# Moving the routing-weight arithmetic and its scatter to slots out of the run-up to the expert stage and into the first expert step

A Trainium2 kernel in raw Bass, reviewed for correctness before it was run.

## The reference

~~~python
import numpy as np
import jax
import jax.numpy as jnp
def _softmax(x, axis=-1):
    return jax.nn.softmax(x, axis=axis)
def _gelu(x):
    return jax.nn.gelu(x, approximate=True)
def _silu(x):
    return jax.nn.silu(x)
def _sigmoid(x):
    return jax.nn.sigmoid(x)
def _layernorm(x, axis=-1, eps=1e-05):
    m = jnp.mean(x, axis=axis, keepdims=True)
    v = jnp.var(x, axis=axis, keepdims=True)
    return (x - m) / jnp.sqrt(v + eps)
def _scatter_add(tgt, idx, src, axis=0):
    return tgt.at[idx].add(src)
def _segment_sum(src, seg, n):
    return jax.ops.segment_sum(src, seg, n)
kernel_name = 'mk_flamingo_gated_d1_seqx_r4_724227'
def setup_inputs(seed: int=0):
    np.random.seed(seed)
    _w = jnp.asarray
    def _rec_inputs():
        import jax
        import jax.numpy as jnp
        _rk = jax.random.key(seed)
        x = -0.000125 + 0.9999 * jax.random.normal(jax.random.fold_in(_rk, 1), (4, 512, 512), jnp.float32)
        _lenS = 512 - jax.random.randint(jax.random.fold_in(_rk, 7), (4,), 0, max(1, 512 // 4) + 1, jnp.int32)
        _lenS2 = 512 - jax.random.randint(jax.random.fold_in(_rk, 8), (4,), 0, max(1, 512 // 4) + 1, jnp.int32)
        itok_BxS_13_99985 = jax.random.randint(jax.random.fold_in(_rk, 11), (4, 512), 13, 99986, jnp.int32)
        _ctx_2048P = jax.random.normal(jax.random.fold_in(_rk, 12), (4, 16, 512), jnp.float32)
        _ctx_2048c = jax.random.dirichlet(jax.random.fold_in(_rk, 512), 0.3 * jnp.ones((16,), jnp.float32), (4, 512))
        _ctx_2048t = jnp.einsum('bsk,bkd->bsd', _ctx_2048c, _ctx_2048P)
        _ctx_2048t = _ctx_2048t * jax.lax.rsqrt(jnp.mean(jnp.square(_ctx_2048t)) + 1e-12) * 0.953939
        ctx_2048 = 6.82029e-06 + 0.0200006 * (_ctx_2048t + 0.3 * jax.random.normal(jax.random.fold_in(_rk, 612), (4, 512, 512), jnp.float32))
        _g = jax.random.normal(jax.random.fold_in(_rk, 9001), (2, 1), jnp.float32)
        _g = jnp.sign(_g) * jnp.maximum(jnp.abs(_g), 1.0) + (_g == 0) * 1.0
        g_xattn = _g[0]
        g_ffn = _g[1]
        return (x, itok_BxS_13_99985, ctx_2048, g_xattn, g_ffn)
    x, itok_BxS_13_99985, ctx_2048, g_xattn, g_ffn = _rec_inputs()
    def _L0_xattn_setup():
        import jax, jax.numpy as jnp
        import numpy as np
        B, S, D = (4, 1024, 512)
        E = 4
        F = 2048 // E
        VOCAB = 25000
        key = jax.random.key(seed)
        k1, k2, k3, k4, k5 = jax.random.split(key, 5)
        hidden_states = jax.random.normal(k1, (B, S, D), dtype=jnp.float32)
        token_ids = jax.random.randint(k2, (B, S), 0, VOCAB, dtype=jnp.int64)
        Wg = jax.random.normal(k3, (E, F, D), dtype=jnp.float32) * 0.02
        Wu = jax.random.normal(k4, (E, F, D), dtype=jnp.float32) * 0.02
        Wd = jax.random.normal(k5, (E, D, F), dtype=jnp.float32) * 0.02
        return {'hidden_states': hidden_states, 'token_ids': token_ids, 'Wg': Wg, 'Wu': Wu, 'Wd': Wd}
    _L0_xattn_all = _L0_xattn_setup()
    _L0_xattn_in = {k: v for k, v in _L0_xattn_all.items() if k in ()}
    del _L0_xattn_all
    def _L0_ffn_setup():
        import jax, jax.numpy as jnp
        import numpy as np
        E = 16
        K = 2
        D = 512
        I = 352
        CAP = 256
        VOCAB = 32320
        key = jax.random.key(seed)
        ks = jax.random.split(key, 11)
        B, S = (4, 256)
        sd = 1.0 / np.sqrt(D)
        si = 1.0 / np.sqrt(I)
        return {'x': jax.random.normal(ks[0], (B, S, D), jnp.float32), 'input_ids': jax.random.randint(ks[1], (B, S), 0, VOCAB, dtype=jnp.int64), 'gate_w': jax.random.normal(ks[2], (E, D), jnp.float32) * sd, 'gate_b': jax.random.normal(ks[3], (E,), jnp.float32) * 0.01, 'W1': jax.random.normal(ks[4], (E, I, D), jnp.float32) * sd, 'W3': jax.random.normal(ks[5], (E, I, D), jnp.float32) * sd, 'W2': jax.random.normal(ks[6], (E, D, I), jnp.float32) * si, 'Ws1': jax.random.normal(ks[7], (I, D), jnp.float32) * sd, 'Ws3': jax.random.normal(ks[8], (I, D), jnp.float32) * sd, 'Ws2': jax.random.normal(ks[9], (D, I), jnp.float32) * si}
    _L0_ffn_all = _L0_ffn_setup()
    _L0_ffn_in = {k: v for k, v in _L0_ffn_all.items() if k in ('input_ids', 'gate_w', 'gate_b', 'W1', 'W3', 'W2', 'Ws1', 'Ws3', 'Ws2')}
    del _L0_ffn_all
    return {'x': x, 'itok_BxS_13_99985': itok_BxS_13_99985, 'ctx_2048': ctx_2048, 'g_xattn': g_xattn, 'g_ffn': g_ffn, 'L0_ffn_input_ids': _L0_ffn_in['input_ids'], 'L0_ffn_gate_w': _L0_ffn_in['gate_w'], 'L0_ffn_gate_b': _L0_ffn_in['gate_b'], 'L0_ffn_W1': _L0_ffn_in['W1'], 'L0_ffn_W3': _L0_ffn_in['W3'], 'L0_ffn_W2': _L0_ffn_in['W2'], 'L0_ffn_Ws1': _L0_ffn_in['Ws1'], 'L0_ffn_Ws3': _L0_ffn_in['Ws3'], 'L0_ffn_Ws2': _L0_ffn_in['Ws2']}
def reference(x, itok_BxS_13_99985, ctx_2048, g_xattn, g_ffn, L0_ffn_input_ids, L0_ffn_gate_w, L0_ffn_gate_b, L0_ffn_W1, L0_ffn_W3, L0_ffn_W2, L0_ffn_Ws1, L0_ffn_Ws3, L0_ffn_Ws2):
    import jax
    import jax.numpy as jnp
    def _L0_xattn_ref(hidden_states, token_ids, Wg, Wu, Wd):
        import jax, jax.numpy as jnp
        import numpy as np
        B, S, D = (4, 1024, 512)
        E = 4
        F = 2048 // E
        VOCAB = 25000
        tokens_per_expert = VOCAB // E
        tid = jnp.clip(token_ids, 0, VOCAB - 1)
        expert_ids = jnp.minimum(tid // tokens_per_expert, E - 1)
        out = jnp.zeros_like(hidden_states)
        for e in range(E):
            g = jax.nn.silu(jnp.einsum('bsd,fd->bsf', hidden_states, Wg[e]))
            u = jnp.einsum('bsd,fd->bsf', hidden_states, Wu[e])
            y = jnp.einsum('bsf,df->bsd', g * u, Wd[e])
            out = jnp.where((expert_ids == e)[..., None], y, out)
        return out
    def _L0_ffn_ref(x, input_ids, gate_w, gate_b, W1, W3, W2, Ws1, Ws3, Ws2):
        import jax, jax.numpy as jnp
        import numpy as np
        E = 16
        K = 2
        D = 512
        I = 352
        CAP = 256
        VOCAB = 32320
        shape = x.shape
        xt = x.reshape(-1, D)
        T = xt.shape[0]
        logits = xt.astype(jnp.float32) @ gate_w.astype(jnp.float32).T
        scores = jnp.sqrt(jax.nn.softplus(logits))
        _, idx = jax.lax.top_k(scores + gate_b, K)
        w = jnp.take_along_axis(scores, idx, axis=1)
        w = w / jnp.sum(w, axis=1, keepdims=True)
        e = idx.reshape(-1)
        onehot = jax.nn.one_hot(e, E, dtype=jnp.int32)
        pos = jnp.sum(onehot * (jnp.cumsum(onehot, axis=0) - 1), axis=1)
        valid = pos < CAP
        posc = jnp.where(valid, pos, 0)
        x_pairs = jnp.repeat(xt, K, axis=0)
        x_pairs = jnp.where(valid[:, None], x_pairs, 0.0)
        buf = jnp.zeros((E, CAP, D), xt.dtype).at[e, posc].add(x_pairs)
        g = jnp.einsum('ecd,eid->eci', buf, W1).astype(jnp.float32)
        u = jnp.einsum('ecd,eid->eci', buf, W3).astype(jnp.float32)
        h = (jax.nn.silu(g) * u).astype(xt.dtype)
        out = jnp.einsum('eci,edi->ecd', h, W2)
        y_pairs = out[e, posc] * (w.reshape(-1) * valid)[:, None]
        y = y_pairs.reshape(T, K, D).sum(axis=1)
        gs = jax.nn.silu((xt @ Ws1.T).astype(jnp.float32))
        us = (xt @ Ws3.T).astype(jnp.float32)
        shared = (gs * us).astype(xt.dtype) @ Ws2.T
        return (y + shared).astype(x.dtype).reshape(shape)
    x = x + jnp.tanh(g_xattn[0]) * _L0_xattn_ref(_layernorm(x, axis=-1), itok_BxS_13_99985, ctx_2048, ctx_2048, ctx_2048)
    x = x + jnp.tanh(g_ffn[0]) * _L0_ffn_ref(_layernorm(x, axis=-1), L0_ffn_input_ids, L0_ffn_gate_w, L0_ffn_gate_b, L0_ffn_W1, L0_ffn_W3, L0_ffn_W2, L0_ffn_Ws1, L0_ffn_Ws3, L0_ffn_Ws2)
    return x
_drawn_inputs = setup_inputs
def setup_inputs(seed=0):
    import zlib
    import numpy as np
    out = dict(_drawn_inputs(seed))
    spreads = {}
    factors = {}
    for name, (base, spread) in spreads.items():
        noise = np.random.default_rng([zlib.crc32(name.encode()), seed]).standard_normal(out[name].shape)
        drawn = base * np.exp(spread * noise) if base else spread * noise
        out[name] = jnp.asarray(drawn.astype(out[name].dtype))
    for name, factor in factors.items():
        out[name] = (out[name] * factor).astype(out[name].dtype)
    return out
~~~

## The kernel before

This version passed the check below.

Parts that the change does not touch are left out, as marked.

~~~python
import numpy as np
import concourse.bass as bass
from concourse import mybir
from contextlib import ExitStack
F32 = mybir.dt.float32
F32R = mybir.dt.float32r
BF16 = mybir.dt.bfloat16
I32 = mybir.dt.int32
ALU = mybir.AluOpType
ACT = mybir.ActivationFunctionType
AX = mybir.AxisListType
P = 128
TOK, D = 2048, 512
KD = D // P
NJ = TOK // P
E1, VOCAB1 = 4, 25000
NT = NJ + E1 - 1
E2, CAP = 16, 256
I_MLP = 352
NI = 3
IP = NI * P
LOG0 = I_MLP - 2 * P
TB = 4
NB = NJ // TB
BT = TB * P
NA = CAP // P
NQ = E2 * NA
EPS = 1e-5
PAD = TOK
C_ID, C_TRI, C_ONE, C_IOTA = 0, P, 2 * P, 3 * P
C_TOKP, C_TOKJ = 4 * P, 4 * P + NJ
C_KEEP = C_TOKJ + NJ
C_EM = C_KEEP + E2 * NJ
C_SPARE = C_EM + E2
C_END = C_SPARE + NQ
def constants():
# ... lines 37 to 44 left out
    c[:, C_EM:C_EM + E2] = np.arange(E2) - E2
    c[:, C_SPARE:C_SPARE + NQ] = np.arange(P)[:, None] + P * (np.arange(NQ) % NA)[None, :]
    return c
def gated_layer(nc, x, ids, ctx_t, gates, w13, w2, gate_b, const, out):
    stack = ExitStack()
    with stack:
        def sb(name, shape, dt=F32):
            return stack.enter_context(nc.sbuf_tensor(name, shape, dt))
        def sem(name):
            return stack.enter_context(nc.semaphore(name))
        xh = nc.dram_tensor("xh", (TOK, 2 * D), F32).ap()
# ... lines 56 to 58 left out
        PC = KD * IP
        assert PC == NI * D
        SW = 3 * PC
        CX = E1 * KD * D
        slot0 = sb("slot0", [P, 2 * SW], F32R)
        arena = sb("arena", [P, 2 * CX + 4 * KD * P], F32R)
        SLOT = [(slot0[:, 0:SW], slot0[:, SW:2 * SW]),
# ... lines 66 to 70 left out
        A_LO = SW + 2 * PC
        A_HID = A_LO + KD * BT
        A_HI = A_HID + 4 * NI * BT
# ... lines 74 to 83 left out
        gate_in = sb("gate_in", [P, 2])
        tg = sb("tg", [P, 2])
        tok_i = sb("tok_i", [P, NJ], I32)
        bias_b = sb("bias_b", [P, E2])
        small = sb("small", [P, 32 * NJ])
        big = [sb(f"big{n}", [P, NJ, E2]) for n in range(7)]
        qhot = sb("qhot", [P, 2 * NJ * 4 * NQ], BF16)
        small_i = sb("small_i", [P, 6 * NJ], I32)
        cnt_i = sb("cnt_i", [P, 2, E1], I32)
        idx1 = sb("idx1", [P, NT, 2], I32)
        tile_e = sb("tile_e", [P, NT], I32)
        idx2 = sb("idx2", [P, NQ, 2], I32)
        w_slot = sb("w_slot", [P, NQ])
        cur = sb("cur", [P, 8], I32)
        front = sb("front", [P, 4, D])
# ... lines 99 to 111 left out
        onehot = [front[:, 2 * k:2 * k + 2, :].rearrange("p a d -> p (a d)").bitcast(BF16)
                  .rearrange("p (b n) -> p b n", n=P) for k in range(2)]
        q_tok = [qhot[:, 0:NJ * 2 * NQ].rearrange("p (b n) -> p b n", b=NJ),
                 log_sb[:, :].bitcast(BF16).rearrange("p (b n) -> p b n", b=NJ)]
        q_w = [qhot[:, (2 + 3 * k) * NJ * NQ:(5 + 3 * k) * NJ * NQ].rearrange("p (b n) -> p b n", b=NJ) for k in range(2)]
        def bank(name):
            return stack.enter_context(nc.psum_tensor(name, [P, 512], F32))
        psT = [bank(f"psT{n}") for n in range(2)]
        psG = [bank(f"psG{n}") for n in range(4)]
        psY = [bank(f"psY{n}") for n in range(2)]
        in_const, in_ids, in_gates, in_bias = (sem(n) for n in ("in_const", "in_ids", "in_gates", "in_bias"))
# ... lines 123 to 132 left out
        r2_tot, r2_pre, r2_hot, r2_src, r2_idx = (sem(f"r2_{n}") for n in ("tot", "pre", "hot", "src", "idx"))
        r2_whot, r2_wsrc, r2_w = (sem(f"r2_{n}") for n in ("whot", "wsrc", "w"))
        xa_idx, xb_idx, xh_idx = sem("xa_idx"), sem("xb_idx"), sem("xh_idx")
        xa_here = [sem(f"xa_here{n}") for n in range(2)]
# ... lines 137 to 158 left out
        EARLY = NJ - 2
# ... lines 160 to 248 left out
        def _(pool):
# ... lines 250 to 258 left out
            def low_ctx(e):
                pool.wait_ge(ctx_hi_done, e + 1)
                pool.wait_ge(ctx_lo_done, e)
                c = slice(e * KD * D, (e + 1) * KD * D)
                pool.tensor_tensor(ctx_lo[:, c], ctx_raw(e), as_f32(ctx_hi[:, c]), ALU.subtract).then_inc(ctx_lo_done, 1)
            def step(t, par, known):
                if have(known, 0):
# ... lines 266 to 334 left out
        def _(act):
            act.wait_ge(in_gates, 16)
            act.activation(tg[:, :], gate_in[:, :], ACT.Tanh).then_inc(tg_ready, 1)
            act.activation(s_sb[:, D:D + 2], gate_in[:, :], ACT.Silu)
            for e in range(E1):
# ... lines 340 to 344 left out
            def step(t, par, known):
# ... lines 346 to 348 left out
                if have(known, 0):
                    act.wait_ge(p_ps, t + 1)
                    if had(known, 0):
                        act.wait_ge(gu_ready, t)
                    act.activation(s_sb[:, 0:D], psG[0][:, :], ACT.Silu).then_inc(s_ready, 1)
                if have(known, 1):
                    act.wait_ge(hT_ps, t + 2)
# ... lines 356 to 376 left out
            def silu(n):
                b, c = SEQ[n]
                act.wait_ge(up_ps, n + 1)
                if n:
                    act.wait_ge(hid_ready, n)
                act.activation(s_sb[:, 0:BT], psG[2 * (n % 2)][:, :], ACT.Silu).then_inc(silu_ready, 1)
                if c == 2:
                    if b:
                        act.wait_ge(log_ps, b)
                    else:
                        act.wait_ge(spare_sent, 16 * NA)
                    act.activation(log_sb[:, :], psG[2 * (n % 2)][:, :], ACT.Copy).then_inc(log_copied, 1)
            def high(n):
                b, c = SEQ[n]
# ... lines 391 to 397 left out
            def rows(j):
                act.wait_ge(y2_ps, j + 1)
                if j >= 2:
                    act.wait_ge(o_ready, j - 1)
                act.activation(ys[:, j % 2, :], psY[j % 2][:, :], ACT.Copy, scale=tg[:, 1:2]).then_inc(y2_copied, 1)
            def router(n, dst, src, f, **kw):
                act.wait_ge(soft_in, n)
# ... lines 405 to 437 left out
            def rows3(e, first):
                if first:
                    act.wait_ge(r2_w, 1)
                for a in range(NA):
                    act.wait_ge(y3_ps, e * NA + a + 1)
                    if not first:
                        act.wait_ge(added[a], e * 16)
                    act.activation(ys[:, a, :], psY[a][:, :], ACT.Copy,
                                   scale=w_slot[:, bass.ds(e * NA + a, 1)]).then_inc(y3_ready, 1)
            def step(e, r, known):
                more = known is None or known + 1 < E2
                def silu(c):
                    act.wait_ge(up3_ps, e * NI + c + 1)
                    if known != 0 and c == 0:
                        act.wait_ge(hid3, e * NI)
                    act.activation(s_sb[:, c * CAP:(c + 1) * CAP], psG[c][:, 0:CAP], ACT.Silu).then_inc(silu3, 1)
                def high(c):
                    act.wait_ge(hid3, e * NI + c + 1)
# ... lines 456 to 481 left out
        def _(dve):
# ... lines 483 to 495 left out
            def low_ctx(e):
                dve.wait_ge(ctx_hi_done, e + 1)
                c = slice(e * KD * D, (e + 1) * KD * D)
                dve.tensor_tensor(ctx_lo[:, c], ctx_raw(e), as_f32(ctx_hi[:, c]), ALU.subtract).then_inc(ctx_lo_done, 1)
            dve.wait_ge(in_ids, 16)
            link(dve.tensor_copy(S(0), tok_i[:, :]))
            for e in range(1, E1):
                link(dve.tensor_scalar(S(e), S(0), float(VOCAB1 // E1 * e), None, ALU.is_ge))
            link(dve.tensor_scalar(S(4), S(1), -1.0, 1.0, ALU.mult, ALU.add))
            link(dve.tensor_tensor(S(5, 2), S(1, 2), S(2, 2), ALU.subtract))
            link(dve.tensor_copy(S(7), S(3)))
            dve.wait_ge(in_const, 16)
# ... lines 508 to 514 left out
            link(dve.tensor_tensor_scan(S(14)[:, 0:E1], ones[:, 0:E1], S(13)[:, 0:E1], 0.0, ALU.mult, ALU.add))
            link(dve.tensor_tensor(S(15)[:, 0:E1], S(14)[:, 0:E1], S(13)[:, 0:E1], ALU.subtract))
            link(dve.tensor_tensor(S(16)[:, 0:E1], S(15)[:, 0:E1], psY[0][:, 0:E1], ALU.add))
            link(dve.tensor_tensor(S(17, E1).rearrange("p (e j) -> p e j", e=E1), run, over(S(16)[:, 0:E1], NJ), ALU.add))
            link(dve.tensor_tensor(S(21, E1), S(17, E1), S(4, E1), ALU.mult))
            link(dve.tensor_reduce(S(25), S(21, E1).rearrange("p (e j) -> p j e", e=E1), AX.X, ALU.add))
            link(dve.tensor_scalar(SI(0), S(25), -1.0, None, ALU.add))
            link(dve.tensor_scalar(SI(1), SI(0), P - 1, None, ALU.bitwise_and))
# ... lines 523 to 525 left out
            q = q_tok[0]
            link(dve.tensor_tensor(q_w[0][:, :, 0:NT], along(iota[:, 0:NT], NJ), over(S(27), NT), ALU.is_equal))
            dve.tensor_tensor(q[:, :, 0:NT], q_w[0][:, :, 0:NT], over(tok_part[0], NT), ALU.mult)
            dve.tensor_tensor(q[:, :, NT:2 * NT], q_w[0][:, :, 0:NT], over(tok_part[1], NT), ALU.mult).then_inc(r1_hot, 1)
            link(dve.tensor_scalar(S(28, 2)[:, 0:NT], iota[:, 0:NT], float(P), S(14)[:, 0:1], ALU.mult, ALU.is_ge))
            for e in range(1, E1 - 1):
# ... lines 532 to 543 left out
            NEWTON = 11
            def step(t, par, known):
                one, two = have(known, 2), have(known, -2)
                if two:
# ... lines 548 to 551 left out
                    if known is None or known >= 4:
                        dve.wait_ge(xh_sent[par], landed(t - 4, par))
                    dve.scalar_tensor_tensor(xh_sb[:, par, 0:D], psY[0][:, :], tg[:, 0:1], xb[:, par, :],
                                             ALU.mult, ALU.add).then_inc(x1_ready, 1)
                def low_h():
                    dve.wait_ge(hT_hi, t + 2)
                    dve.tensor_tensor(hT[1], psT[0][:, :], as_f32(hT[0]), ALU.subtract).then_inc(hT_lo, 1)
                def gate():
                    dve.wait_ge(s_ready, t + 1)
                    if had(known, 0):
                        dve.wait_ge(gT_ps, t)
                    dve.tensor_tensor(gu[:, 0:D], s_sb[:, 0:D], psG[0][:, :], ALU.mult).then_inc(gu_ready, 1)
                if known == FIRST + 1:
                    low_h()
# ... lines 566 to 568 left out
                def low_g():
                    if have(known, -1):
                        dve.wait_ge(gT_hi, t)
                        dve.tensor_tensor(gT[1], psT[1][:, :], as_f32(gT[0]), ALU.subtract).then_inc(gT_lo, 1)
                cs = slice(0 if one else 1, 2 if two else 1)
                i = None
# ... lines 575 to 586 left out
                if one or two:
# ... lines 588 to 601 left out
                    V, Y, T, R, B = (nwt[:, m, cs] for m in range(5))
# ... lines 603 to 616 left out
                if have(known, 0) and known != 0:
                    gate()
                if have(known, 1) and known not in (FIRST + 1, 0):
                    low_h()
            def NORMS(k, known):
                return k + 1
            stage1(dve, step)
            def split(s, c, r):
                dve.wait_ge(w_hi[c], s + 1)
                dve.tensor_tensor(piece(SLOT[r][1], c), raw[:, c, :], as_f32(piece(SLOT[r][0], c)),
                                  ALU.subtract).then_inc(w_lo[c], 1)
            for c in range(3):
                split(0, c, 0)
            def transposed(j):
                dve.wait_ge(bT_hi, j + 1)
                b = bl[(j // TB) % 2]
                s = slice((j % TB) * P, (j % TB + 1) * P)
                dve.tensor_tensor(b[1][:, :, s], chunks(psT[j % 2][:, :]), as_f32(b[0][:, :, s]),
                                  ALU.subtract).then_inc(bT_lo, 1)
            def gate(n):
                dve.wait_ge(silu_ready, n + 1)
                if n:
                    dve.wait_ge(hid_hi, n)
                    dve.wait_ge(hid_lo, n)
                dve.tensor_tensor(gu[:, 0:BT], s_sb[:, 0:BT], psG[2 * (n % 2) + 1][:, :], ALU.mult).then_inc(hid_ready, 1)
            def low(n):
                b, c = SEQ[n]
                dve.wait_ge(hid_hi, n + 1)
                s = slice(c * BT, (c + 1) * BT)
                dve.tensor_tensor(hid[:, b % 2, 1, s], gu[:, 0:BT], as_f32(hid[:, b % 2, 0, s]),
                                  ALU.subtract).then_inc(hid_lo, 1)
            def hidden(n):
                gate(n)
                low(n)
            def take_logits(b):
                dve.wait_ge(log_ps, b + 1)
                src = psY[1][:, :].rearrange("p (j n) -> p j n", j=TB)[:, :, LOG0:LOG0 + E2]
                dve.tensor_copy(logits[:, b * TB:(b + 1) * TB, :], src).then_inc(log_ready, 1)
            for j in range(TB):
                transposed(j)
            for b in range(2):
                for i in range(NI):
                    hidden(NI * b + i)
                    if i == 1:
                        take_logits(b)
                    if i < 2:
                        for j in (TB * (b + 1) + 2 * i, TB * (b + 1) + 2 * i + 1):
                            transposed(j)
                if b == 0:
                    split(1, 0, 1)
                    split(1, 1, 1)
            for j in range(TB * (NB - 1), NJ):
                transposed(j)
            hidden(2 * NI)
            hidden(2 * NI + 1)
            take_logits(NB - 2)
            take_logits(NB - 1)
            B = [x_[:, :, :] for x_ in big]
            L = logits[:, :, :]
            dve.wait_ge(log_ready, NB)
            dve.scalar_tensor_tensor(B[0], L, -1.0, L, ALU.mult, ALU.max).then_inc(soft_in, 1)
            dve.wait_ge(soft, 1)
            dve.tensor_scalar(B[2], B[1], 1.0, None, ALU.add).then_inc(soft_in, 1)
            dve.wait_ge(soft_in, 2)
            link(dve.tensor_scalar(B[4], B[2], -1.0, None, ALU.add))
            link(dve.tensor_scalar(B[0], B[4], 1e-30, None, ALU.max))
            link(dve.reciprocal(B[0], B[0]))
            link(dve.tensor_tensor(B[0], B[0], B[1], ALU.mult))
            link(dve.scalar_tensor_tensor(B[4], B[4], 0.0, B[1], ALU.is_equal, ALU.mult))
            link(dve.scalar_tensor_tensor(B[4], L, 0.0, B[4], ALU.max, ALU.add))
            dve.wait_ge(soft, 2)
            link(dve.tensor_tensor(B[6], B[3], B[0], ALU.mult))
            dve.tensor_tensor(B[3], B[6], B[4], ALU.add).then_inc(soft_in, 1)
            dve.wait_ge(soft, 3)
            hidden(2 * NI + 2)
            dve.wait_ge(in_bias, 16)
            link(dve.tensor_tensor(B[0], B[5], along(bias_b[:, :], NJ), ALU.add))
            em = along(cst[:, C_EM:C_EM + E2], NJ)
            pick = [B[1], B[2]]
            for k in range(2):
                m, i = S(k), S(2 + k)
                link(dve.tensor_reduce(m, B[0], AX.X, ALU.max))
                link(dve.tensor_tensor(B[3], B[0], over(m, E2), ALU.is_equal))
                link(dve.tensor_tensor(B[3], B[3], em, ALU.mult))
                link(dve.tensor_reduce(i, B[3], AX.X, ALU.min))
                link(dve.tensor_tensor(pick[k], em, over(i, E2), ALU.is_equal))
                if k == 0:
                    hidden(2 * NI + 3)
                    link(dve.scalar_tensor_tensor(B[0], pick[0], -3e38, B[0], ALU.mult, ALU.add))
            by_e = B[3].rearrange("p j e -> p (j e)").rearrange("p (e j) -> p j e", e=E2)
            link(dve.tensor_tensor(by_e, pick[0], pick[1], ALU.add))
            flat = [b_.rearrange("p j e -> p (j e)") for b_ in B]
            link(dve.tensor_tensor_scan(flat[4], cst[:, C_KEEP:C_KEEP + E2 * NJ], flat[3], 0.0, ALU.mult, ALU.add))
            count = flat[4].rearrange("p (e j) -> p e j", e=E2)
            dve.tensor_copy(S(4), count[:, :, NJ - 1]).then_inc(r2_tot, 1)
            hidden(2 * NI + 4)
            for k in range(2):
                link(dve.tensor_tensor(B[6], pick[k], B[5], ALU.mult))
                link(dve.tensor_reduce(S(5 + k), B[6], AX.X, ALU.add))
            link(dve.tensor_tensor(S(7), S(5), S(6), ALU.add))
            link(dve.reciprocal(S(7), S(7)))
            for k in range(2):
                link(dve.scalar_tensor_tensor(S(5 + k), S(5 + k), tg[:, 1:2], S(7), ALU.mult, ALU.mult))
            hidden(NB * NI - 1)
            dve.wait_ge(r2_pre, 1)
            link(dve.tensor_tensor(flat[0].rearrange("p (e j) -> p e j", e=E2), count, over(psT[0][:, 0:E2], NJ), ALU.add))
            pos = flat[0].rearrange("p (e j) -> p j e", e=E2)
            for k in range(2):
                link(dve.tensor_tensor(B[6], pick[k], pos, ALU.mult))
                link(dve.tensor_reduce(S(8 + k), B[6], AX.X, ALU.add))
            link(dve.scalar_tensor_tensor(S(10, 2), S(2, 2), float(CAP), S(8, 2), ALU.mult, ALU.add))
            link(dve.tensor_scalar(SI(0, 2), S(10, 2), float(E2 * CAP - 1), None, ALU.add))
            link(dve.tensor_scalar(SI(2, 2), SI(0, 2), P - 1, None, ALU.bitwise_and))
            link(dve.tensor_scalar(SI(4, 2), SI(0, 2), 7, None, ALU.arith_shift_right))
            link(dve.tensor_copy(S(12, 4), SI(2, 4)))
            link(dve.tensor_scalar(S(16, 2), S(8, 2), float(CAP), 1024.0, ALU.is_gt, ALU.mult))
            link(dve.tensor_tensor(S(14, 2), S(14, 2), S(16, 2), ALU.add))
            qn = [along(iota[:, 0:NQ], NJ), [over(S(14 + k), NQ) for k in range(2)]]
            for k in range(2):
                dve.tensor_tensor(onehot[k], along(iota, NJ), over(S(12 + k), P), ALU.is_equal)
                q, tile = q_tok[k], q_w[k][:, :, 0:NQ]
                link(dve.tensor_tensor(tile, qn[0], qn[1][k], ALU.is_equal))
                for m in range(2):
                    i = dve.tensor_tensor(q[:, :, m * NQ:(m + 1) * NQ], tile, over(tok_part[m], NQ), ALU.mult)
                i.then_inc(r2_hot, 1)
            short = S(22, 2)[:, 0:NJ].bitcast(BF16)
            rest = S(5, 2)
            for m in range(3):
                link(dve.tensor_copy(short, rest))
                link(dve.tensor_copy(S(24 + 2 * m, 2), short))
                if m < 2:
                    link(dve.tensor_tensor(S(30, 2), rest, S(24 + 2 * m, 2), ALU.subtract))
                    rest = S(30, 2)
            dve.wait_ge(r2_src, 1)
            U = [S(n, 2) for n in (16, 18, 20, 22)]
            link(dve.tensor_copy(U[3], psT[1][:, 0:NQ]))
            link(dve.tensor_tensor(U[3], psT[1][:, NQ:2 * NQ], U[3], ALU.add))
            link(dve.tensor_scalar(U[0], U[3], 0.0, None, ALU.is_equal))
            link(dve.tensor_scalar(U[1], U[3], 2.0, 2.0 * PAD + 1, ALU.mult, ALU.add))
            link(dve.scalar_tensor_tensor(idx2[:, :, 0], U[0], -2.0 * PAD, U[1], ALU.mult, ALU.add))
            link(dve.tensor_tensor(U[2], U[0], cst[:, C_SPARE:C_SPARE + NQ], ALU.mult))
            dve.scalar_tensor_tensor(idx2[:, :, 1], U[3], float(PAD), U[2], ALU.add, ALU.add).then_inc(r2_idx, 1)
            for k in range(2):
                for m in (2, 1, 0):
                    w = over(S(24 + 2 * m, 2)[:, k * NJ:(k + 1) * NJ], NQ)
                    i = dve.tensor_tensor(q_w[k][:, :, m * NQ:(m + 1) * NQ], q_w[k][:, :, 0:NQ], w, ALU.mult)
                i.then_inc(r2_whot, 1)
            def gathered(e):
                for a in range(NA):
                    dve.wait_ge(g_hi, e * NA + a + 1)
                    s = slice(a * P, (a + 1) * P)
                    dve.tensor_tensor(bl[0][1][:, :, s], chunks(psT[a][:, :]), as_f32(bl[0][0][:, :, s]),
                                      ALU.subtract).then_inc(g_lo, 1)
            def step(e, r, known):
                more = known is None or known + 1 < E2
                def gate(c):
                    s = slice(c * CAP, (c + 1) * CAP)
                    dve.wait_ge(silu3, e * NI + c + 1)
                    if known != 0 and c == 0:
                        dve.wait_ge(hid3_lo, e * NI)
                    dve.tensor_tensor(gu[:, s], s_sb[:, s], psG[c][:, CAP:2 * CAP], ALU.mult).then_inc(hid3, 1)
                def low(c):
                    s = slice(c * CAP, (c + 1) * CAP)
                    dve.wait_ge(hid3_hi, e * NI + c + 1)
                    dve.tensor_tensor(hid[:, r, 1, s], gu[:, s], as_f32(hid[:, r, 0, s]), ALU.subtract).then_inc(hid3_lo, 1)
                if more:
                    split(e + 2, 1, r)
                gate(0)
                split(e + 1, 2, 1 - r)
                low(0)
                gate(1)
                low(1)
                gate(2)
                if more:
                    gathered(e + 1)
                low(2)
                if known is None or known + 3 <= E2:
                    split(e + 3, 0, 1 - r)
            gathered(0)
            split(2, 0, 0)
            dve.wait_ge(r2_wsrc, 1)
            link(dve.tensor_copy(U[0], psG[3][:, 0:NQ]))
            link(dve.tensor_tensor(U[1], psG[3][:, NQ:2 * NQ], U[0], ALU.add))
            dve.tensor_tensor(w_slot[:, :], psG[3][:, 2 * NQ:3 * NQ], U[1], ALU.add).then_inc(r2_w, 1)
            stage3(dve, step)
        @block.tensor
        def _(pe):
            def product(ps, left, right, n, total):
                for m, (a, b) in enumerate(((0, 0), (0, 1), (1, 0))):
                    ins = pe.matmul(ps, left[a], right[b], start=n == 0 and m == 0, stop=n == total - 1 and m == 2)
                return ins
            def transpose4(ps, src):
                for k in range(KD):
                    ins = pe.transpose(ps[:, k * P:(k + 1) * P], src[:, k * P:(k + 1) * P], ident)
                return ins
            pe.wait_ge(in_const, 16)
            pe.wait_ge(r1_tot, 1)
            pe.matmul(psY[0][:, 0:E1], tri, S12(small)[:, 0:E1], start=True, stop=True)
            pe.matmul(psY[0][:, E1:2 * E1], ones, S12(small)[:, 0:E1], start=True, stop=True).then_inc(r1_pre, 1)
            pe.wait_ge(r1_hot, 1)
            for j in range(NJ):
                ins = pe.matmul(psY[1][:, 0:2 * NT], onehot[0][:, j, :], q_tok[0][:, j, 0:2 * NT], start=j == 0, stop=j == NJ - 1)
            ins.then_inc(r1_src, 1)
            pe.wait_ge(r1_idx, 1)
            pe.nop(nofuse=True)
            def weights(t):
                return pe.value_load(tile_e[0:1, bass.ds(t, 1)], min_val=0, max_val=E1 - 1)
            def ctx(w, k):
                return [c[:, bass.ds(w * (KD * D) + k * D, D)] for c in (ctx_hi, ctx_lo)]
            def step(t, par, known):
                if have(known, 0):
                    w = weights(t)
                    pe.wait_ge(ctx_lo_done, pe.snap(w + 1))
                if have(known, -1):
                    pe.wait_ge(gu_ready, t)
                    transpose4(psT[1], gu[:, 0:D]).then_inc(gT_ps, 1)
                if have(known, 0):
                    pe.wait_ge(hT_lo, t + 1)
                    for k in range(KD):
                        s = slice(k * P, (k + 1) * P)
                        ins = product(psG[0][:, :], [hT[0][:, s], hT[1][:, s]], ctx(w, k), k, KD)
                    ins.then_inc(p_ps, 1)
                if have(known, 1):
                    pe.wait_ge(h_ready, t + 2)
                    transpose4(psT[0], h[:, (par + 1) % 2, :]).then_inc(hT_ps, 1)
                if have(known, -1):
                    v = weights(t - 1)
                    pe.wait_ge(gT_lo, t)
                    if have(known, -2):
                        pe.wait_ge(x1_ready, t - 1)
                    for k in range(KD):
                        s = slice(k * P, (k + 1) * P)
                        ins = product(psY[0][:, :], [gT[0][:, s], gT[1][:, s]], ctx(v, k), k, KD)
                    ins.then_inc(y_ps, 1)
            stage1(pe, step)
            def transposed(j):
                pe.wait_ge(ht_here[j % 4], 16 * (j // 4 + 1))
                if j >= 2:
                    pe.wait_ge(bT_lo, j - 1)
                else:
                    pe.wait_ge(gT_lo, NT)
                transpose4(psT[j % 2], ht[:, j % 4, :]).then_inc(bT_ps, 1)
            def up(n):
                b, c = SEQ[n]
                pe.wait_ge(bT_lo, TB * (b + 1))
                if n >= 2:
                    pe.wait_ge(hid_ready, n - 1)
                if n >= 2 and SEQ[n - 2][1] == 2:
                    pe.wait_ge(log_copied, SEQ[n - 2][0] + 1)
                for m in range(2):
                    pe.wait_ge(w_lo[m], 1)
                    for k in range(KD):
                        o = k * IP + c * P
                        left = [piece(s, m)[:, o:o + P] for s in SLOT[0]]
                        ins = product(psG[2 * (n % 2) + m][:, :], left, [part[:, k, :] for part in bl[b % 2]], k, KD)
                    if m == 0 and n in LOG_AT:
                        a = LOG_AT.index(n)
                        pe.wait_ge(log_copied, a + 1)
                        if a:
                            pe.wait_ge(log_ready, a)
                        if a >= 2:
                            pe.wait_ge(y2_copied, TB * 2)
                        for j in range(TB):
                            s = slice(j * P, (j + 1) * P)
                            t = pe.transpose(psY[1][:, s], log_sb[:, s], ident)
                        t.then_inc(log_ps, 1)
                ins.then_inc(up_ps, 1)
            def down(j):
                b = j // TB
                if j % TB == 0:
                    pe.wait_ge(hid_lo, seq_end(b))
                    pe.wait_ge(w_lo[2], 1)
                if j % 2:
                    pe.wait_ge(log_ready, min(2 * (b // 2 + 1), NB))
                if j >= 2:
                    pe.wait_ge(y2_copied, j - 1)
                for c in range(NI):
                    o = c * BT + (j % TB) * P
                    left = [hid[:, b % 2, m, o:o + P] for m in range(2)]
                    right = [piece(s, 2)[:, c * D:(c + 1) * D] for s in SLOT[0]]
                    ins = product(psY[j % 2][:, :], left, right, c, NI)
                ins.then_inc(y2_ps, 1)
            for j in range(TB):
                transposed(j)
            for b in range(2):
                for i in range(NI):
                    up(NI * b + i)
                    if i < 2:
                        for j in (TB * (b + 1) + 2 * i, TB * (b + 1) + 2 * i + 1):
                            transposed(j)
            for j in range(TB * (NB - 1), NJ):
                down(j - 3 * TB)
                transposed(j)
            for j in range(TB, 2 * TB):
                down(j)
            for n in range(2 * NI, NB * NI):
                up(n)
            pe.wait_ge(r2_tot, 1)
            pe.matmul(psT[0][:, 0:E2], tri, small[:, 4 * NJ:5 * NJ], start=True, stop=True).then_inc(r2_pre, 1)
            def to_slots(k, ps, q, ready, n):
                pe.wait_ge(ready, k + 1)
                for j in range(NJ):
                    ins = pe.matmul(ps[:, 0:n], onehot[k][:, j, :], q[k][:, j, :],
                                    start=k == 0 and j == 0, stop=k == 1 and j == NJ - 1)
                return ins
            for j in range(TB * (NB - 2), NJ - 2):
                down(j)
            to_slots(0, psT[1], q_tok, r2_hot, 2 * NQ)
            down(NJ - 2)
            to_slots(1, psT[1], q_tok, r2_hot, 2 * NQ).then_inc(r2_src, 1)
            down(NJ - 1)
            to_slots(0, psG[3], q_w, r2_whot, 3 * NQ)
            to_slots(1, psG[3], q_w, r2_whot, 3 * NQ).then_inc(r2_wsrc, 1)
            def gathered(e, r, first):
                for a in range(NA):
                    n = 2 * r + a
                    pe.wait_ge(g_here[n], landed(e, r))
                    if not first:
                        pe.wait_ge(g_lo, (e - 1) * NA + a + 1)
                    transpose4(psT[a], ht[:, n, :]).then_inc(g_ps, 1)
            def down3(e, r, first):
                pe.wait_ge(hid3_lo, (e + 1) * NI)
                pe.wait_ge(w_lo[2], e + 2)
                for a in range(NA):
                    if not first:
                        pe.wait_ge(y3_ready, (e - 1) * NA + a + 1)
                    for c in range(NI):
                        o = c * CAP + a * P
                        left = [hid[:, 1 - r, m, o:o + P] for m in range(2)]
                        right = [piece(s, 2)[:, c * D:(c + 1) * D] for s in SLOT[r]]
                        ins = product(psY[a][:, :], left, right, c, NI)
                    ins.then_inc(y3_ps, 1)
            def step(e, r, known):
                pe.wait_ge(g_lo, (e + 1) * NA)
                for m in range(2):
                    pe.wait_ge(w_lo[m], e + 2)
                for c in range(NI):
                    if known != 0:
                        pe.wait_ge(hid3, (e - 1) * NI + c + 1)
                    for m in range(2):
                        for k in range(KD):
                            o = k * IP + c * P
                            left = [piece(s, m)[:, o:o + P] for s in SLOT[1 - r]]
                            ins = product(psG[c][:, m * CAP:(m + 1) * CAP], left,
                                          [part[:, k, 0:CAP] for part in bl[0]], k, KD)
                    ins.then_inc(up3_ps, 1)
                if known is None or known + 1 < E2:
                    gathered(e + 1, 1 - r, False)
                if known is None or known > 0:
                    down3(e - 1, r, known == 1)
            gathered(0, 0, True)
            stage3(pe, step)
            down3(E2 - 1, 1 - (E2 - 1) % 2, False)
SEQ = [(b, c) for b in range(NB - 2) for c in (2, 0, 1)] + [
    (NB - 2, 2), (NB - 1, 2), (NB - 2, 0), (NB - 2, 1), (NB - 1, 0), (NB - 1, 1)]
LOG_AT = [SEQ.index((b, 2)) + 1 for b in range(NB)]
def seq_end(b):
    return 1 + max(n for n, (a, _) in enumerate(SEQ) if a == b)
def S12(small):
    return small[:, 12 * NJ:13 * NJ]
def kernel(**inputs):
    import concourse.bacc as bacc
    from concourse.bass_utils import run_bass_kernel_spmd
    f = {k: np.asarray(v) for k, v in inputs.items()}
    def side(w):
        e = w.shape[0]
        t = np.zeros((e, P, KD, IP), w.dtype)
        t[:, :, :, :I_MLP] = w.reshape(e, I_MLP, KD, P).transpose(0, 3, 2, 1)
        return t
    def down(w):
        e = w.shape[0]
        t = np.zeros((e, IP, D), w.dtype)
        t[:, :I_MLP, :] = w.transpose(0, 2, 1)
        return t.reshape(e, NI, P, D).transpose(0, 2, 1, 3).reshape(e, P, NI * D)
    w1 = side(np.concatenate([f["L0_ffn_Ws1"][None], f["L0_ffn_W1"]]))
    w3 = side(np.concatenate([f["L0_ffn_Ws3"][None], f["L0_ffn_W3"]]))
    w1[0, :, :, I_MLP:I_MLP + E2] = f["L0_ffn_gate_w"].reshape(E2, KD, P).transpose(2, 1, 0)
    arrays = {
        "x": f["x"].reshape(TOK, D),
        "ids": f["itok_BxS_13_99985"].reshape(P, NJ),
        "ctx_t": f["ctx_2048"].reshape(E1, D, KD, P).transpose(0, 3, 2, 1).reshape(E1, P, KD * D),
        "gates": np.broadcast_to(np.concatenate([f["g_xattn"], f["g_ffn"]])[None, :], (P, 2)),
        "w13": np.stack([w1, w3], 2).reshape(E2 + 1, P, 2, KD * IP),
        "w2": down(np.concatenate([f["L0_ffn_Ws2"][None], f["L0_ffn_W2"]])),
        "gate_b": np.broadcast_to(f["L0_ffn_gate_b"][None, :], (P, E2)),
        "const": constants(),
    }
    arrays = {"in_" + k: np.ascontiguousarray(v) for k, v in arrays.items()}
    nc = bacc.Bacc("TRN2", target_bir_lowering=False, num_devices=1)
    args = [nc.dram_tensor(k, v.shape, mybir.dt.from_np(v.dtype), kind="ExternalInput").ap() for k, v in arrays.items()]
    args.append(nc.dram_tensor("out", (TOK + CAP, D), F32, kind="ExternalOutput").ap())
    gated_layer(nc, *args)
    r = run_bass_kernel_spmd(nc, [arrays], core_ids=[0])
    return np.asarray(r.results[0]["out"])[:TOK].reshape(f["x"].shape)
~~~

## The change

The first expert gather needs only the token indices, so work on the routing weights should not stand in front of it. VectorE now normalises the two scores while it waits for `r2_src`, and splits them into three bf16 parts after `r2_idx` has been sent. The products with the slot one-hots become `weigh(0)` before `gathered(0)` and `weigh(1)` after it. TensorE does the two weight `to_slots` passes inside step 0, after the transposes for expert 1, and VectorE builds `w_slot` at the end of its own step 0, before ScalarE scales expert 0's rows.

~~~diff
--- before.py
+++ after.py
@@ -709,15 +709,8 @@
             link(dve.tensor_tensor_scan(flat[4], cst[:, C_KEEP:C_KEEP + E2 * NJ], flat[3], 0.0, ALU.mult, ALU.add))
             count = flat[4].rearrange("p (e j) -> p e j", e=E2)
             dve.tensor_copy(S(4), count[:, :, NJ - 1]).then_inc(r2_tot, 1)
             hidden(2 * NI + 4)
-            for k in range(2):
-                link(dve.tensor_tensor(B[6], pick[k], B[5], ALU.mult))
-                link(dve.tensor_reduce(S(5 + k), B[6], AX.X, ALU.add))
-            link(dve.tensor_tensor(S(7), S(5), S(6), ALU.add))
-            link(dve.reciprocal(S(7), S(7)))
-            for k in range(2):
-                link(dve.scalar_tensor_tensor(S(5 + k), S(5 + k), tg[:, 1:2], S(7), ALU.mult, ALU.mult))
             hidden(NB * NI - 1)
             dve.wait_ge(r2_pre, 1)
             link(dve.tensor_tensor(flat[0].rearrange("p (e j) -> p e j", e=E2), count, over(psT[0][:, 0:E2], NJ), ALU.add))
             pos = flat[0].rearrange("p (e j) -> p j e", e=E2)
@@ -738,16 +731,15 @@
                 link(dve.tensor_tensor(tile, qn[0], qn[1][k], ALU.is_equal))
                 for m in range(2):
                     i = dve.tensor_tensor(q[:, :, m * NQ:(m + 1) * NQ], tile, over(tok_part[m], NQ), ALU.mult)
                 i.then_inc(r2_hot, 1)
-            short = S(22, 2)[:, 0:NJ].bitcast(BF16)
-            rest = S(5, 2)
-            for m in range(3):
-                link(dve.tensor_copy(short, rest))
-                link(dve.tensor_copy(S(24 + 2 * m, 2), short))
-                if m < 2:
-                    link(dve.tensor_tensor(S(30, 2), rest, S(24 + 2 * m, 2), ALU.subtract))
-                    rest = S(30, 2)
+            for k in range(2):
+                link(dve.tensor_tensor(B[6], pick[k], B[5], ALU.mult))
+                link(dve.tensor_reduce(S(5 + k), B[6], AX.X, ALU.add))
+            link(dve.tensor_tensor(S(7), S(5), S(6), ALU.add))
+            link(dve.reciprocal(S(7), S(7)))
+            for k in range(2):
+                link(dve.scalar_tensor_tensor(S(5 + k), S(5 + k), tg[:, 1:2], S(7), ALU.mult, ALU.mult))
             dve.wait_ge(r2_src, 1)
             U = [S(n, 2) for n in (16, 18, 20, 22)]
             link(dve.tensor_copy(U[3], psT[1][:, 0:NQ]))
             link(dve.tensor_tensor(U[3], psT[1][:, NQ:2 * NQ], U[3], ALU.add))
@@ -755,13 +747,22 @@
             link(dve.tensor_scalar(U[1], U[3], 2.0, 2.0 * PAD + 1, ALU.mult, ALU.add))
             link(dve.scalar_tensor_tensor(idx2[:, :, 0], U[0], -2.0 * PAD, U[1], ALU.mult, ALU.add))
             link(dve.tensor_tensor(U[2], U[0], cst[:, C_SPARE:C_SPARE + NQ], ALU.mult))
             dve.scalar_tensor_tensor(idx2[:, :, 1], U[3], float(PAD), U[2], ALU.add, ALU.add).then_inc(r2_idx, 1)
-            for k in range(2):
+            short = S(22, 2)[:, 0:NJ].bitcast(BF16)
+            rest = S(5, 2)
+            for m in range(3):
+                link(dve.tensor_copy(short, rest))
+                link(dve.tensor_copy(S(24 + 2 * m, 2), short))
+                if m < 2:
+                    link(dve.tensor_tensor(S(30, 2), rest, S(24 + 2 * m, 2), ALU.subtract))
+                    rest = S(30, 2)
+            def weigh(k):
                 for m in (2, 1, 0):
                     w = over(S(24 + 2 * m, 2)[:, k * NJ:(k + 1) * NJ], NQ)
                     i = dve.tensor_tensor(q_w[k][:, :, m * NQ:(m + 1) * NQ], q_w[k][:, :, 0:NQ], w, ALU.mult)
                 i.then_inc(r2_whot, 1)
+            weigh(0)
             def gathered(e):
                 for a in range(NA):
                     dve.wait_ge(g_hi, e * NA + a + 1)
                     s = slice(a * P, (a + 1) * P)
@@ -791,14 +792,16 @@
                     gathered(e + 1)
                 low(2)
                 if known is None or known + 3 <= E2:
                     split(e + 3, 0, 1 - r)
+                if known == 0:
+                    dve.wait_ge(r2_wsrc, 1)
+                    link(dve.tensor_copy(U[0], psG[3][:, 0:NQ]))
+                    link(dve.tensor_tensor(U[1], psG[3][:, NQ:2 * NQ], U[0], ALU.add))
+                    dve.tensor_tensor(w_slot[:, :], psG[3][:, 2 * NQ:3 * NQ], U[1], ALU.add).then_inc(r2_w, 1)
             gathered(0)
+            weigh(1)
             split(2, 0, 0)
-            dve.wait_ge(r2_wsrc, 1)
-            link(dve.tensor_copy(U[0], psG[3][:, 0:NQ]))
-            link(dve.tensor_tensor(U[1], psG[3][:, NQ:2 * NQ], U[0], ALU.add))
-            dve.tensor_tensor(w_slot[:, :], psG[3][:, 2 * NQ:3 * NQ], U[1], ALU.add).then_inc(r2_w, 1)
             stage3(dve, step)
         @block.tensor
         def _(pe):
             def product(ps, left, right, n, total):
@@ -924,10 +927,8 @@
             to_slots(0, psT[1], q_tok, r2_hot, 2 * NQ)
             down(NJ - 2)
             to_slots(1, psT[1], q_tok, r2_hot, 2 * NQ).then_inc(r2_src, 1)
             down(NJ - 1)
-            to_slots(0, psG[3], q_w, r2_whot, 3 * NQ)
-            to_slots(1, psG[3], q_w, r2_whot, 3 * NQ).then_inc(r2_wsrc, 1)
             def gathered(e, r, first):
                 for a in range(NA):
                     n = 2 * r + a
                     pe.wait_ge(g_here[n], landed(e, r))
@@ -961,8 +962,11 @@
                                           [part[:, k, 0:CAP] for part in bl[0]], k, KD)
                     ins.then_inc(up3_ps, 1)
                 if known is None or known + 1 < E2:
                     gathered(e + 1, 1 - r, False)
+                if known == 0:
+                    to_slots(0, psG[3], q_w, r2_whot, 3 * NQ)
+                    to_slots(1, psG[3], q_w, r2_whot, 3 * NQ).then_inc(r2_wsrc, 1)
                 if known is None or known > 0:
                     down3(e - 1, r, known == 1)
             gathered(0, 0, True)
             stage3(pe, step)
~~~

## The check

The check is the build for the chip, then a run in the instruction-level simulator with its race detector on. The run must end, and the outputs must be finite and agree with the reference within bounds. The ways it can end:

A. it passes
B. a data race: two accesses to the same memory (SBUF, PSUM or DRAM) that nothing orders, a PSUM bank conflict among them
C. a semaphore race: a wait that different increments can meet, or an increment or clear that is not ordered with a wait and can change what the wait sees
D. deadlock or hang: instructions wait on each other for ever, whether the build finds the cycle, the simulator stops, or the run times out
E. NaN or inf turns up in an output or on the way
F. wrong values: finite, but they differ from the reference by more than the check allows
G. a read of memory that was never written or still holds another tile's data, or an access out of bounds
H. the build refuses the kernel: no space, an operand or instruction that the hardware rules do not allow, or a check of the builder such as low-precision accumulation
I. the chip stops the program with an error

## The review, before the run

**Inputs of the moved arithmetic.** `pick[0]`, `pick[1]` and `B[5]` must outlive the position code. That code writes only `B[0]` and `B[6]`, `S(8)` to `S(17)`, `SI`, `onehot`, `q_tok` and the tile in `q_w`. `S(5..7)` is untouched in between, and every step on `B[6]` is linked. Safe.

**Scratch overlap.** `short` is `S(22, 2)[:, 0:NJ]`, the first 16 columns of `U[3]`. It is now written straight after the unlinked `idx2[:, :, 1]` instruction, which reads `U[3]`. This is write-after-read on one in-order engine. The passing version already has that shape: in the weight products, m=2 and m=1 read `q_w[k][:, :, 0:NQ]` and m=0 overwrites it with no wait. `S(24..31)` is clear of `U` and ends at column 512 of 512. `U[0]` and `U[1]` are dead by the time step 0 reuses them.

**PSUM.** `psG[3]` was last written by `up(11)` and read by `gate(11)`. Expert steps use `psG[c]` with c in 0..2, so `psG[3]` is free in step 0 and is not overwritten after VectorE reads it. The group starts at k=0, j=0 and stops at k=1, j=15. It writes 96 columns and 96 are read.

**Ordering that the old `r2_whot` wait gave TensorE.** It stood before `gathered(0)`, which overwrites `psT[0]` and `psT[1]`; VectorE reads the prefix and the slot tokens there. The order now comes from linked reads, then `r2_idx`, then the indirect gather that needs `idx2`, then `pe.wait_ge(g_here[n], landed(e, r))`. Step 0's writes to `psG[0..2]` still wait for `g_lo` 2, which follows all earlier VectorE reads.

**Ordering that the old `r2_wsrc` wait gave VectorE.** `gathered(0)` waits on `g_hi`, which follows TensorE's transposes and so every `down(j)`. Rewrites of `hid` still follow the last stage-2 matmuls.

**Counts.** `r2_whot` gets 1 from `weigh(0)` and 1 from `weigh(1)`; TensorE waits for 1 then 2. `r2_wsrc` and `r2_w` get one increment each. The `r2_wsrc` and `r2_w` increments sit under `known == 0`, a step the existing `known != 0` and `known == 1` tests show to be peeled. No link enters the rolled loop.

**Deadlock.**
- TensorE in step 0 needs `r2_whot` 2. VectorE gives it after `gathered(0)`, which needs only TensorE's earlier transposes.
- VectorE reaches `dve.wait_ge(r2_wsrc, 1)` after `gathered(1)`, `low(2)` and `split(3, 0, 1)`. TensorE issues expert 1's transposes before its `to_slots`, so `g_hi` 3 and 4 can arrive.
- ScalarE takes `r2_w` in `rows3(0, True)`. Its product comes from `down3(0)` in TensorE's step 1, so the call should sit in ScalarE's step 1. VectorE's step 0 needs only `silu3` 3, `hid3_hi` 3, `g_hi` 4 and `w_hi` 4/3/2, which mirror ScalarE's step 0. A cycle would need ScalarE to round weight 3, piece 0 after `rows3(0)`, which is unlikely.

**Longer lifetimes.** `onehot` lives in `front` and `q_w` in `qhot`, and both are now read until late in TensorE's step 0, after gathers 0 and 1 have landed in `ht`. This deserves the least trust, because the definition of `ht` is not shown. If `ht` shared `front`, the gather would overwrite the one-hots or would have to wait for `r2_wsrc`. The old kernel signalled `r2_idx` before the weight products so that the gather could run beside them. That makes sense only if `ht` is separate from `front`. `ys` and `log_sb` do not hold the one-hots.

**Numerics.** The operations and their order within each value are the same, including the three-part bf16 split. `w_slot` is fully written before ScalarE reads it.

Chances: A 82, B 6, C 1, D 6, E 1, F 2, G 1, H 1, I 0.

Forecast: A

## The result

The version failed with a data race.

~~~text
RaceCondition: Single-core race (core 0)
WRITE(small) without proper synchronization with prior op READ(small) which is DVE instruction #575, but this WRITE is only synchronized with DVE instructions through #574.
Prior Instruction I-2497 : DVE TensorScalarPtr wait:S[chain]>=79 out=[dt.int32@idx2_set+1:[[64, 128], [2, 32]]] in=[dt.float32@small_set+352:[[512, 128], [1, 32]], 2048, dt.float32@small_set+320:[[512, 128], [1, 32]]] op0=AluOpType.add reverse0=False op1=AluOpType.add reverse1=False apply_transpose=False is_tensor_scalar_addr=False is_scalar_tensor_tensor=True is_tensor_tensor_scan=False negate_second_output=False  update:S[r2_idx]++1
Current Instruction I-2498 : DVE TensorCopy out=[dt.bfloat16@small_set+704:[[1024, 128], [1, 32]]] in=[dt.float32@small_set+80:[[512, 128], [1, 32]]]  update:S[chain]++1
~~~

## The repair

A later version passed the same check. Against the failing version:

~~~diff
--- before.py
+++ after.py
@@ -742,18 +742,19 @@
             dve.wait_ge(r2_src, 1)
             U = [S(n, 2) for n in (16, 18, 20, 22)]
             link(dve.tensor_copy(U[3], psT[1][:, 0:NQ]))
             link(dve.tensor_tensor(U[3], psT[1][:, NQ:2 * NQ], U[3], ALU.add))
             link(dve.tensor_scalar(U[0], U[3], 0.0, None, ALU.is_equal))
             link(dve.tensor_scalar(U[1], U[3], 2.0, 2.0 * PAD + 1, ALU.mult, ALU.add))
             link(dve.scalar_tensor_tensor(idx2[:, :, 0], U[0], -2.0 * PAD, U[1], ALU.mult, ALU.add))
             link(dve.tensor_tensor(U[2], U[0], cst[:, C_SPARE:C_SPARE + NQ], ALU.mult))
             dve.scalar_tensor_tensor(idx2[:, :, 1], U[3], float(PAD), U[2], ALU.add, ALU.add).then_inc(r2_idx, 1)
+            dve.wait_ge(r2_idx, 1)
             short = S(22, 2)[:, 0:NJ].bitcast(BF16)
             rest = S(5, 2)
             for m in range(3):
                 link(dve.tensor_copy(short, rest))
                 link(dve.tensor_copy(S(24 + 2 * m, 2), short))
                 if m < 2:
                     link(dve.tensor_tensor(S(30, 2), rest, S(24 + 2 * m, 2), ALU.subtract))
                     rest = S(30, 2)
             def weigh(k):
~~~

## Why

The fault is scratch reuse across two neighbouring VectorE instructions, one of which is outside the `link` chain.

With `NJ` = 16, `U[3]` is `S(22, 2)`, columns 352 to 383 of `small`. The change moved `short = S(22, 2)[:, 0:NJ].bitcast(BF16)` to just after the index arithmetic. `short` covers columns 352 to 367, the first half of `U[3]`, viewed as 32 bf16 elements from element 704.

The last reader of `U[3]` is `dve.scalar_tensor_tensor(idx2[:, :, 1], U[3], float(PAD), U[2], ALU.add, ALU.add).then_inc(r2_idx, 1)`. The message prints it as #575, reading `small` at 352 and 320. Column 320 is `U[2]`, `S(20, 2)`. It waits for `S[chain]>=79` but increments only `r2_idx`.

The next instruction is `link(dve.tensor_copy(short, rest))` with `rest = S(5, 2)`. The message shows its input at column 80, which is 5 × 16, so this is the m=0 trip of the split loop. Later trips read `S(30, 2)`, column 480. It writes bf16 at 704 and carries no wait in the message.

The chain value that VectorE has already waited for covers work up to #574. The completion of #575 appears only in `r2_idx`, which VectorE did not wait for. Hence "only synchronized with DVE instructions through #574": a write over bytes whose earlier read is not known to have finished.

In the version before, the split ran before `dve.wait_ge(r2_src, 1)`, and its last use of `short` was linked before `U[3]` was written. After the idx2 instruction came the weight products, which write `q_w` and not `small`. The next write in this scratch, to `U[0]`, followed `r2_whot` and `r2_wsrc`. The move put an unlinked reader directly in front of an overlapping writer.

The repair is the single line `dve.wait_ge(r2_idx, 1)`. The only increment of `r2_idx` in the printed code is the one on #575, so the wait holds VectorE until that read is complete and only then lets `short` be written. This is a real ordering on the conflicting read, so it cures the fault and does not merely silence the check. The later linked split instructions come after it in the same stream.

Nothing else in the repair changed. The moved normalisation, `weigh(0)`, `weigh(1)`, the `to_slots` passes in step 0 and the late `w_slot` block passed as they stood in the repaired version.

One thing stays open. In the weight products, m=2 and m=1 read `q_w[k][:, :, 0:NQ]` and m=0 writes it with no wait, and that passed in the version before. There the write has the same access pattern as the reads. Here a bf16 write covers half of an fp32 read. Whether that difference is what the detector goes by is not shown. The definition of `link` is also not printed; its behaviour is inferred from the `chain` fields in the message.

## On a chip

Not established: the Trainium skill's page "VectorE: DVE Perf Modes" measures stale read-after-write between Vector instructions with no semaphore and says the drain is not a data-visibility fence, but it gives no measurement of this write-after-read case. If the write did overtake the read, the first 16 columns of `idx2[:, :, 1]` could be computed from bf16 fragments of the weights. That consequence rests on the code alone, and no run on a chip is shown.

## The review in hindsight

The review found the exact pair and then dismissed it: "This is write-after-read on one in-order engine. The passing version already has that shape". Two things were assumed there: that program order counts as synchronisation, and that the `q_w` precedent is the same case. That precedent is an in-place write with the same access pattern as its readers. This one is a bf16 write over half of an fp32 operand.

The printed code argued against relying on engine order. `gate(n)` overwrites `gu`, which VectorE's own `low(n-1)` read, and it first runs `dve.wait_ge(hid_lo, n)`. In the printed code only VectorE increments that semaphore. The expert-step `gate` does the same with `hid3_lo`. Asking which semaphore reports the idx2 instruction complete gives `r2_idx`, which the copy to `short` never waits for.

The review put its distrust on `ht` and `front` instead, and gave B 6. Its checks of PSUM, counts and deadlock were not contradicted by the repaired run.

## What to carry to other kernels

When code is moved within one engine's stream, list each scratch range it writes and find the earlier readers and writers of those bytes in the new order, on every engine, using byte offsets where a bitcast is involved. Then check that the new compute writer waits, at the right count, on the semaphore that each of them increments or on one that follows it, or, for earlier compute of its own engine, that an explicit drain stands between; two TensorE matmuls or transposes, which complete in program order, need neither between them, different row tiles apart. An instruction that signals another engine's semaphore instead of the local chain drops out of the chain, and program order alone did not satisfy the race detector here. A similar-looking unordered pair that passed is no proof that another will pass, and no proof that either is ordered on a chip; here the access patterns differed as well.
